# A change to a kernel

A Trainium2 kernel in raw Bass. Each change is traced through the code before it is run; then its result is given, and at the end why.

## The inputs

From the reference program:

~~~python
kernel_name = 'mk_adaln_d1_jaxref_r4_8f7cc7'
_drawn_inputs = setup_inputs
def setup_inputs(seed: int=0):
    np.random.seed(seed)
    _w = jnp.asarray
    def _L0_attn_setup():
        import jax, jax.numpy as jnp
        import numpy as np
        import math
        DIM = 256
        H = 16
        DK = DIM // H
        SEG = 128
        NN = 2
        DIL = 4
        B, L = (2, 2048)
        def _attn(q, k, v):
            scores = jnp.einsum('bshqd,bshkd->bshqk', q, k) / math.sqrt(q.shape[-1])
            a = jax.nn.softmax(scores, axis=-1)
            return jnp.einsum('bshqk,bshkd->bshqd', a, v)
        key = jax.random.key(seed)
        ks = jax.random.split(key, 9)
        scale = 1.0 / math.sqrt(DIM)
        def lin(k):
            return jax.random.normal(k, (DIM, DIM), jnp.float32) * scale
        return {'x': jax.random.normal(ks[0], (B, L, DIM), jnp.float32), 'Wq': lin(ks[1]), 'bq': jnp.zeros((DIM,), jnp.float32), 'Wk': lin(ks[2]), 'bk': jnp.zeros((DIM,), jnp.float32), 'Wv': lin(ks[3]), 'bv': jnp.zeros((DIM,), jnp.float32), 'Wo': lin(ks[4]), 'bo': jnp.zeros((DIM,), jnp.float32)}
    _L0_attn_in = _L0_attn_setup()
    def _L0_ffn_setup():
        import jax, jax.numpy as jnp
        import numpy as np
        B, N, D, E, R, K = (4, 512, 256, 8, 64, 2)
        key = jax.random.key(seed)
        ks = jax.random.split(key, 5)
        scale = 0.02
        return {'x': jax.random.normal(ks[0], (B, N, D), dtype=jnp.float32), 'gate_w': jax.random.normal(ks[1], (D, E), dtype=jnp.float32) * scale, 'Wu': jax.random.normal(ks[2], (E, D, R), dtype=jnp.float32) * scale, 'Wv': jax.random.normal(ks[3], (E, D, R), dtype=jnp.float32) * scale, 'Wo': jax.random.normal(ks[4], (E, R, D), dtype=jnp.float32) * scale}
    _L0_ffn_in = _L0_ffn_setup()
    _L0_c = _w((lambda *s: np.random.randn(*s).astype(np.float32) * 0.05)(8, 256))
    _L0_wmod = _w((lambda *s: np.random.randn(*s).astype(np.float32) * 0.05)(256, 6 * 256) * 256 ** (-0.5))
    _d = {'L0_attn_x': _L0_attn_in['x'], 'L0_attn_Wq': _L0_attn_in['Wq'], 'L0_attn_bq': _L0_attn_in['bq'], 'L0_attn_Wk': _L0_attn_in['Wk'], 'L0_attn_bk': _L0_attn_in['bk'], 'L0_attn_Wv': _L0_attn_in['Wv'], 'L0_attn_bv': _L0_attn_in['bv'], 'L0_attn_Wo': _L0_attn_in['Wo'], 'L0_attn_bo': _L0_attn_in['bo'], 'L0_ffn_gate_w': _L0_ffn_in['gate_w'], 'L0_ffn_Wu': _L0_ffn_in['Wu'], 'L0_ffn_Wv': _L0_ffn_in['Wv'], 'L0_ffn_Wo': _L0_ffn_in['Wo'], 'L0_c': _L0_c, 'L0_wmod': _L0_wmod}
    _x0 = _d['L0_attn_x']
    _d['L0_attn_x'] = jax.random.normal(jax.random.fold_in(jax.random.key(seed), 1), (8, 2048, 256), dtype=_x0.dtype)
    del _x0
    return _d
def setup_inputs(seed=0):
    import zlib
    import numpy as np
    out = dict(_drawn_inputs(seed))
    spreads = {'L0_attn_bq': (0.0, 0.8),
     'L0_attn_bk': (0.0, 0.8),
     'L0_attn_bv': (0.0, 0.1),
     'L0_attn_bo': (0.0, 0.332)}
    factors = {'L0_ffn_gate_w': 8.0, 'L0_ffn_Wu': 8.0, 'L0_ffn_Wv': 8.0, 'L0_ffn_Wo': 8.0}
    for name, (base, spread) in spreads.items():
        noise = np.random.default_rng([zlib.crc32(name.encode()), seed]).standard_normal(out[name].shape)
        drawn = base * np.exp(spread * noise) if base else spread * noise
        out[name] = jnp.asarray(drawn.astype(out[name].dtype))
    for name, factor in factors.items():
        out[name] = (out[name] * factor).astype(out[name].dtype)
    return out
~~~

## The kernel

This version passes the check below. Parts that the changes do not touch are left out, as marked.

~~~python
from contextlib import ExitStack
import concourse.bass as bass
from concourse import mybir
ALU = mybir.AluOpType
ACT = mybir.ActivationFunctionType
AX_X = mybir.AxisListType.X
F32 = mybir.dt.float32
F32R = mybir.dt.float32r
BF16 = mybir.dt.bfloat16
U32 = mybir.dt.uint32
P = 128
DIM = 256
CH = DIM // P
HEADS = 16
DK = DIM // HEADS
HP = HEADS // CH
DIL = 4
ND = P // DIL
NG = 5
NEXP, RANK = 8, 64
ER = NEXP * RANK
EPS = 1e-5
PLACES = 2 * 8 + 2
OWN = NG - 1
STACK = 6 * DK
# ... lines 26 to 28 left out
VW = DK + 1
HC = 32
OW = 4 * VW + HC
# ... lines 32 to 45 stand in the diff
    if not (isinstance(value, int) and value <= 0):
        eng.wait_ge(sem, value)
def wait_apart(eng, sem, value, passed):
    if not (isinstance(value, int) and value <= 0):
        eng.wait_ge(sem, value)
        eng.sem_inc(passed, 1)
def adaln_block(nc, x, wq, bq, wk, bk, wv, bv, wo, bo, gate_w, w_up, w_gate, w_down, c, wmod, out):
    batches, length, _ = x.shape
    segs = length // P
# ... lines 55 to 58 left out
    x_pairs = x.rearrange("b (s i p) d -> (b s) p i d", i=2, p=P)
    out_pairs = out.rearrange("b (s i p) d -> (b s) p i d", i=2, p=P)
    ctx = ExitStack()
    with ctx:
        def sb(name, shape, dt=F32):
            return ctx.enter_context(nc.sbuf_tensor(name, shape, dt))
        def sem(name):
            return ctx.enter_context(nc.semaphore(name))
        vseg_words = ND * HEADS * VW
        v_scr = nc.dram_tensor("v_scr", [batches * (segs + 4), ND, HEADS * VW], F32, kind="Internal").ap()
        g_scr = nc.dram_tensor("g_scr", [batches, 3 * DIM], F32, kind="Internal").ap()
# ... lines 70 to 72 left out
        w_hi = sb("w_hi", [P, 5120], F32R)
        w_lo = sb("w_lo", [P, 5120], F32R)
        gatew = sb("gatew", [P, CH, NEXP])
        bqk = sb("bqk", [P, 2, CH])
        bv_bc = sb("bv_bc", [P, DIM])
        modT = sb("modT", [P, 4 * CH * batches + 1])
        onehot = sb("onehot", [P, NG], F32)
        cT = sb("cT", [P, CH, batches])
        sT_c = sb("sT_c", [P, CH, batches])
        QS = sb("QS", [P, RING, HP, CH, 2 * P], BF16)
        KS = sb("KS", [P, RING, HP, CH, 2 * P], BF16)
        KD = sb("KD", [P, HP * CH, PLACES, ND], BF16)
        v_ring = sb("v_ring", [P, RING, 2 * HEADS * VW + 16])
# ... lines 86 to 88 left out
        v_blk = sb("v_blk", [P, 2, HEADS, 4, VW])
        probs = sb("probs", [P, PROBS, CH, 2, P])
# ... lines 91 to 96 left out
        o_grp = sb("o_grp", [P, HEADS, NG, DK])
        o_sum = sb("o_sum", [P, 2, HEADS, DK])
        x_in = sb("x_in", [P, 2, 2, DIM])
# ... lines 100 to 132 left out
        y32 = sb("y32", [P, 2, DIM])
        sT_hi = sb("sT_hi", [P, 2, 4, P], F32R)
        sT_lo = sb("sT_lo", [P, 2, 4, P], F32R)
# ... lines 136 to 142 stand in the diff
        ps_d = [ctx.enter_context(nc.psum_tensor(f"ps_d{n}", [P, 512], F32)) for n in range(2)]
# ... lines 144 to 149 stand in the diff
        setup_v = sem("setup_v")
        setup_p = sem("setup_p")
        setup_a = sem("setup_a")
        setup_t = sem("setup_t")
        x_loaded = sem("x_loaded")
# ... lines 155 to 177 left out
        rs1_done = sem("rs1_done")
# ... lines 179 to 183 left out
        qk_split = sem("qk_split")
# ... lines 185 to 191 left out
        norm_done = sem("norm_done")
# ... lines 193 to 219 left out
        own_nm = sem("own_nm")
# ... lines 221 to 229 left out
        def rows_of(t, pair):
            if isinstance(pair, int):
                return t[pair]
            return t[bass.ds(pair, 1)].rearrange("a p i d -> (a p) i d")
# ... lines 234 to 241 left out
        def _(sp):
            loads = 0
            def const_load(dst, src, loaded=const_in):
                sp.dma_start(dst, src).then_inc(loaded, 16)
# ... lines 246 to 272 stand in the diff
                        staged(2048 + 1024 * n + 512 * k, 512).rearrange("p (e r) -> p e r", e=NEXP),
# ... lines 274 to 291 stand in the diff
                for a in range(2):
                    row = STACK + a * NG
# ... lines 294 to 299 stand in the diff
                dst = (QS, KS)[n]
                for blk, part in enumerate((Q_PARTS, K_PARTS)[n]):
                    sp.dma_start(dst[blk * DK:(blk + 1) * DK, u, :, :, :].rearrange("c j k t -> c j (k t)"),
                                 parts[:, n, part, :]).then_inc(stack_in[n], 16)
            def load_x(p, u):
                wait_apart(sp, x_loaded, 16 * p, settled)
                wait_apart(sp, xT_done, p - 1, settled)
                sp.dma_start(x_in[:, u % 2, :, :], rows_of(x_pairs, p)).then_inc(x_loaded, 16)
# ... lines 308 to 313 stand in the diff
                    sp.dma_start(x_res[:, (u + 1) % 2, :, :], rows_of(x_pairs, p - 1)).then_inc(res_loaded, 16)
                    sp.dma_start(gates[:, (u + 1) % 2, :],
                                 bass.AP(g_scr.tensor, seq_of(p - 1) * (3 * DIM), [[0, P], [1, 3 * DIM]])
                                 ).then_inc(res_loaded, 16)
                if on(p):
                    wait_apart(sp, v_out, 16 * done(p + 1), settled)
                    wait_apart(sp, vblk_done, 2 * p, settled)
                    load_near_v(1, v_slot(p) + 1)
                if on(p + 1):
                    wait_apart(sp, v_out, 16 * done(p + 2), settled)
                    wait_apart(sp, vblk_done, 2 * p + 1, settled)
# ... lines 325 to 335 left out
                if on(p - 2):
                    wait_apart(sp, res_done, p - 1, settled)
                    sp.dma_start(rows_of(out_pairs, p - 2), x_res[:, u % 2, :, :]).then_inc(stored, 16)
                if on(p + 3):
                    wait_apart(sp, v_out, 16 * (p + 3), settled)
                    wait_apart(sp, v_evac, p + 4, settled)
                    at = v_slot(p + 3)
# ... lines 343 to 348 stand in the diff
            def load_near_v(i, slot):
# ... lines 350 to 357 stand in the diff
            for n in range(2):
                sp.wait_ge(m_in[n], 32 * pairs)
                sp.wait_ge(stack_in[n], 96 * pairs)
        @block.tensor
        def _(pe):
            def split_mm(dst, stat, mov, first, last):
                (s_hi, s_lo), (m_hi, m_lo) = stat, mov
                nc.tensor.matmul(dst, s_hi, m_hi, start=first, stop=False)
                nc.tensor.matmul(dst, s_hi, m_lo, start=False, stop=False)
# ... lines 367 to 390 stand in the diff
                    for use in before:
                        wait(pe, *use)
            def x_transposed(p, u):
                pe.wait_ge(ln1_done, p + 1)
                bank_left(p, (s2_done, 2 * done(p - 5)), (qk_evac, 2 * done(p - 1)))
                for k in range(CH):
                    for i in range(2):
                        mm = nc.tensor.transpose(ps_d[0][:, (2 * k + i) * P:(2 * k + i + 1) * P],
                                                 x_in[:, u % 2, i, k * P:(k + 1) * P], ident[:, :])
                mm.then_inc(xT_done, 1)
            def down(p, i):
# ... lines 402 to 404 left out
                for e in range(4):
                    mm = split_mm(ps_d[1][:, i * DIM:(i + 1) * DIM], (sT_hi[:, i, e, :], sT_lo[:, i, e, :]),
                                  w(4096 + e * DIM, DIM), e == 0, e == 3)
                if i == 1:
                    mm.then_inc(down_done, 1)
            def maxima_transposed(p, i):
# ... lines 411 to 416 left out
                for a in range(2):
                    mm = nc.tensor.transpose(maxT[:, a * 64:(a + 1) * 64].bitcast(BF16),
                                             mparts[:, a, :, :].rearrange("p g h -> p (g h)"), identb[:, :])
                mm.then_inc(mT_done, 1)
            def experts_transposed(p, i):
# ... lines 422 to 426 left out
                for e in range(4):
                    mm = nc.tensor.transpose(ps_d[1][:, e * P:(e + 1) * P], s_act[:, i, e * P:(e + 1) * P],
                                             ident[:, :])
# ... lines 430 to 435 stand in the diff
                    for kk in range(CH):
                        mm = split_mm(ps_d[0][:, k * 2 * P:(k + 1) * 2 * P],
                                      w(512 * n + kk * DIM + k * P, P),
                                      (h_hi[:, kk, :], h_lo[:, kk, :]), kk == 0, kk == CH - 1)
                mm.then_inc(qkv_done, 1)
            def project_v(p):
                bank_left(p, (sT_split, 2 * done(p - 5)), (oT_split, done(p - 5)), (v_evac, p))
                for i in range(2):
                    for kk in range(CH):
                        mm = split_mm(ps_d[1][:, i * DIM:(i + 1) * DIM],
                                      (h_hi[:, kk, i * P:(i + 1) * P], h_lo[:, kk, i * P:(i + 1) * P]),
                                      w(1024 + kk * DIM, DIM), kk == 0, kk == CH - 1)
                mm.then_inc(qkv_done, 1)
            def o_transposed(p):
                pe.wait_ge(osum_done, 2 * p + 2)
                bank_left(p, (v_evac, done(p + 4)), (sT_split, 2 * done(p - 1)))
                for k in range(CH):
                    for i in range(2):
                        mm = nc.tensor.transpose(
# ... lines 455 to 474 left out
            def gate_logits(p):
                pe.wait_ge(g_evac, p + 1)
                for i in range(2):
                    for kk in range(CH):
                        mm = nc.tensor.matmul(lgts[:, i * NEXP:(i + 1) * NEXP], g32[:, kk, i * P:(i + 1) * P],
                                              gatew[:, kk, :], start=(kk == 0), stop=(kk == CH - 1))
                mm.then_inc(lg_done, 1)
            def experts_up(p, i, n):
# ... lines 483 to 489 left out
                for kk in range(CH):
                    mm = split_mm(ps_d[1 - n][:, :],
                                  (g_hi[:, kk, i * P:(i + 1) * P], g_lo[:, kk, i * P:(i + 1) * P]),
                                  w(2048 + 1024 * n + 512 * kk, ER), kk == 0, kk == CH - 1)
                mm.then_inc(uv_done, 1)
            def near_keys(rows, j, k, r):
# ... lines 496 to 504 stand in the diff
                    pe.wait_ge(kd_done, min(2 * p + 3, 2 * pairs) if isinstance(p, int) else 2 * p + 3)
                if t == HP:
                    pe.wait_ge(kd_done, 2 * done(p + 1))
                wait(pe, max_done, 16 * p + t - 1)
                bank = ps_m[t % 2]
                own = slice(i * P, (i + 1) * P)
                for k in range(CH):
                    q = QS[0:STACK, u, j, k, own]
                    nc.tensor.matmul(bank[:, 2 * k * P:(2 * k + 1) * P], q, KS[0:STACK, u, j, k, own],
                                     start=True, stop=True)
                    mm = nc.tensor.matmul(bank[:, (2 * k + 1) * P:(2 * k + 2) * P], q,
                                          near_keys(STACK, j, k, 2 * u + i), start=True, stop=True)
# ... lines 517 to 522 stand in the diff
                bank = ps_s[t % 2]
                own = slice(i * P, (i + 1) * P)
                for k in range(CH):
                    q = QS[0:ROWS, u, j, k, own]
                    nc.tensor.matmul(bank[:, 2 * k * P:(2 * k + 1) * P], KS[0:ROWS, u, j, k, own], q,
                                     start=True, stop=True)
                    mm = nc.tensor.matmul(bank[:, (2 * k + 1) * P:(2 * k + 2) * P],
                                          near_keys(ROWS, j, k, 2 * u + i), q, start=True, stop=True)
                mm.then_inc(ss_done, 1)
            def probs_times_v(p, u, t):
# ... lines 533 to 542 left out
                for k in range(CH):
                    at = (2 * (t % 2) + k) * OW
                    pr = probs[:, t % PROBS, k, :, :]
                    mm = nc.tensor.matmul(bank[:, at:at + 4 * VW], pr[:, 1, :],
                                          v_blk[:, i, k * HP + j, :, :].rearrange("p g w -> p (g w)"),
                                          start=True, stop=True)
                    if n == 7:
                        mm = nc.tensor.matmul(bank[:, at + 4 * VW:at + NG * VW], pr[:, 0, :],
                                              v_own[:, u, i, k * HP + j, :], start=True, stop=True)
                if t % 2 and n < 7:
                    for h in range(4):
                        half, k = divmod(h, CH)
                        v = v_own[:, u, i, k * HP + j - 1 + half, 0:1]
                        mm = nc.tensor.matmul(bank[h * HC:(h + 1) * HC, 512 - P:512], view(v, [(1, HC)]),
                                              probs[:, (t - 1 + half) % PROBS, k, 0, :], start=True, stop=True)
                mm.then_inc(av_done, 1)
            def own_transposed(p, n):
                pe.wait_ge(own_evac, 7 * p + n + 1)
                nc.tensor.transpose(view(ps_o[n % 2][:, 4 * VW:4 * VW + 1], [(OW, 4), (1, HC)]),
                                    own_sb[:, n % 2, :], ident[:, :]).then_inc(own_back, 1)
            def step(p, u):
                for t in range(16):
                    if t in (0, 2) and on(p - 2):
# ... lines 566 to 571 stand in the diff
                        maxima_transposed(p, 1)
                    if t == 5 and on(p - 1):
                        o_transposed(p - 1)
# ... lines 575 to 603 left out
        @block.scalar
        def _(act):
            act.wait_ge(mods_in, 16 * MOD_LOADS)
# ... lines 607 to 623 stand in the diff
                for k in range(CH):
                    ins = nc.scalar.activation(full[:, k, :], ps_d[0][:, k * 2 * P:(k + 1) * 2 * P],
                                               ACT.Identity, scale=mod(n, k, p), bias=mod(n + 1, k, p))
# ... lines 627 to 640 left out
            def v_blocks(p, i):
                act.wait_ge(vdil_in[i], 32 * (p + 1))
                wait(act, av_done, 16 * (p - 1) + 8 * i + 8)
                for g in range(4):
                    rows = slice(g * ND, (g + 1) * ND)
# ... lines 646 to 681 left out
            def tanh_u(p, i):
                act.wait_ge(uv_done, 4 * p + 2 * i + 1)
                wait(act, s1_done, 2 * p + i)
                nc.scalar.activation(th[:, :], ps_d[1][:, :], ACT.Tanh, scale=0.5).then_inc(th_done, 1)
            def step(p, u):
                for t in range(16):
                    if t == 0 and on(p - 1):
                        own_copy(p - 1, 6)
                    if t >= 4 and t % 2 == 0 and on(p):
                        own_copy(p, (t - 4) // 2)
                    if t == 4 and on(p):
# ... lines 693 to 698 stand in the diff
                        act.wait_ge(xT_done, p + 4)
                        wait(act, qkv_done, 3 * (p + 3))
                        modulated(p + 3, 0, h32, h_hi, h_full).then_inc(h_evac, 1)
# ... lines 702 to 737 left out
        def _(dve):
            setup = [0]
            def setup_inc(ins):
                ins.then_inc(setup_v, 1)
                setup[0] += 1
                dve.wait_ge(setup_v, setup[0])
            setup_inc(nc.vector.memset(v_own[:, :, :, :, DK:VW], 1.0))
            setup_inc(nc.vector.memset(v_ring[:, :, 2 * HEADS * VW:2 * HEADS * VW + 16], 0.0))
            dve.wait_ge(setup_a, 1)
# ... lines 747 to 793 stand in the diff
                wait_apart(dve, own, at + 2, settled)
                for i in range(2):
                    nc.vector.bn_aggr(mv[:, i, :], st[:, i, :]).then_inc(own, 1)
                dve.wait_ge(own, at + 4)
                wait(dve, free_sem, free_val)
                nc.vector.tensor_scalar(ve[:, :], mv[:, :, 1], EPS, None, ALU.add).then_inc(done, 1)
            def norm1_stats(p, u):
                dve.wait_ge(x_loaded, 16 * (p + 1))
                layer_norm_stats(lambda i: x_in[:, u % 2, i, :], st1, mv1, ve1, rs1_done, p, own_ln1, 4 * p, ln1_var)
            def norm1(p, u):
                dve.wait_ge(rs1_done, p + 1)
# ... lines 805 to 903 left out
            def gated_u(p, i):
                dve.wait_ge(th_done, 2 * p + i + 1)
                wait(dve, sT_done, 2 * (p - 1) + i + 1)
                nc.vector.scalar_tensor_tensor(out=s_act[:, i, :], in0=th[:, :], scalar=1.0, in1=ps_d[1][:, :],
                                               op0=ALU.add, op1=ALU.mult).then_inc(s1_done, 1)
            def gated_v(p, i):
                dve.wait_ge(s1_done, 2 * p + i + 1)
                dve.wait_ge(uv_done, 4 * p + 2 * i + 2)
                nc.vector.tensor_tensor(s_act[:, i, :], s_act[:, i, :], ps_d[0][:, :], ALU.mult).then_inc(s2_done, 1)
            def experts_out(p, u):
                dve.wait_ge(down_done, p + 1)
                wait(dve, res_done, p)
                nc.vector.tensor_tensor(y32[:, :, :], ps_d[1][:, :].rearrange("p (i d) -> p i d", i=2),
                                        view(gates[:, u % 2, DIM:DIM + 1], [(0, 2), (1, DIM)]),
                                        ALU.mult).then_inc(y_done, 1)
            def low_part(dst, full, high, done):
                nc.vector.tensor_tensor(dst, full, high.bitcast(F32), ALU.subtract).then_inc(done, 1)
            def flat(t):
                return t.rearrange("p k t -> p (k t)")
            def s_low(p, i):
                dve.wait_ge(sT_evac, 2 * p + i + 1)
# ... lines 925 to 930 stand in the diff
                        max_parts(p, 1)
                    if t in (0, 2) and on(p - 2):
                        s_low(p - 2, t // 2)
# ... lines 934 to 967 left out
                        maxima(p + 1, t)
                    if t == 1 and on(p - 1):
# ... lines 970 to 986 stand in the diff
                                        channel_multiplier=1).then_inc(setup_p, 1)
                count += 1
                pool.wait_ge(setup_p, count)
            assert count == ONEHOT_READY
            for m in (ident, identb):
                nc.gpsimd.affine_select(out=m[:, :], in_=m[:, :], compare_op=ALU.not_equal, fill=1.0, base=0,
# ... lines 993 to 1002 stand in the diff
                high, mid, low = (parts[:, n, s, :] for s in range(3))
                at = 2 * (2 * p + n)
                nc.gpsimd.tensor_tensor(x32, x32, high, ALU.subtract).then_inc(own_qk, 1)
                wait_apart(pool, own_qk, at + 1, settled)
                nc.gpsimd.tensor_scalar(mid, x32, 1.0, 0.0, ALU.mult, ALU.add).then_inc(own_qk, 1)
                pool.wait_ge(own_qk, at + 2)
                nc.gpsimd.tensor_tensor(low, x32, mid, ALU.subtract).then_inc(qk_split, 1)
            def sum_groups(p, i):
                pool.wait_ge(norm_done, 8 * p + 4 * i + 4)
                wait(pool, oT_done, p)
                at = 2 * (2 * p + i)
                o = o_grp
                nc.gpsimd.tensor_tensor(o[:, :, 0:2, :], o[:, :, 0:2, :], o[:, :, 2:4, :],
                                        ALU.add).then_inc(own_os, 1)
                pool.wait_ge(own_os, at + 1)
                nc.gpsimd.tensor_tensor(o_sum[:, i, :, :], o[:, :, 0, :], o[:, :, 1, :],
                                        ALU.add).then_inc(own_os, 1)
                pool.wait_ge(own_os, at + 2)
                nc.gpsimd.tensor_tensor(o_sum[:, i, :, :], o_sum[:, i, :, :], o[:, :, 4, :],
                                        ALU.add).then_inc(osum_done, 1)
# ... lines 1023 to 1031 left out
            def last_sum(p, u):
                pool.wait_ge(y_done, p + 1)
                nc.gpsimd.tensor_tensor(x_res[:, u % 2, :, :], x_res[:, u % 2, :, :], y32[:, :, :],
                                        ALU.add).then_inc(res_done, 1)
# ... lines 1036 to 1038 left out
            def step(p, u):
                for t in range(16):
                    if t == 0 and on(p - 2):
                        expert_weight(p - 2, 1)
                    if t == 1 and on(p + 3):
                        pool.wait_ge(h_evac, p + 4)
                        wait(pool, qkv_done, 3 * (p + 3))
                        nc.gpsimd.tensor_tensor(flat(h_lo), flat(h32), flat(h_hi).bitcast(F32),
                                                ALU.subtract).then_inc(h_split, 1)
                    if t == 2 and on(p - 1):
                        sum_groups(p - 1, 1)
                    if t == 3 and on(p - 1):
                        pool.wait_ge(res_loaded, 32 * p)
                        r = (u + 1) % 2
                        nc.gpsimd.tensor_tensor(x_res[:, r, :, :], x_res[:, r, :, :],
                                                view(gates[:, r, 2 * DIM:2 * DIM + 1], [(0, 2), (1, DIM)]),
# ... lines 1055 to 1060 stand in the diff
                        inv_std(ve2, rs2, ln2_var, p - 1, rs2_done)
                    if t == 10 and on(p - 2):
                        last_sum(p - 2, u)
# ... lines 1064 to 1082 left out
    for i, (shape, dtype) in enumerate(_OUTS):
# ... lines 1084 to 1089 left out
~~~

## The check

Each version is built for the chip and then run in the instruction-level simulator with its race detector on. The run must end, and the outputs must be finite and agree with the reference within bounds. A version can fail by a data race, a semaphore race, a deadlock, NaN or inf, wrong values, a read of memory that it has not written, or a refusal by the build. The simulator fills memory that was never written with NaN and refuses most reads of bytes that still belong to an earlier tile.

## Change 1, to the kernel above

~~~diff
--- before.py
+++ after.py
@@ -32,14 +32,18 @@
 RING = 4
 PROBS = 4
 MOD_LOADS = 3
-CONST_LOADS = 31
+QKV_LOADS = 8
+CONST_LOADS = 24
 SILU_READY = 3
-GATES_READY = 14
-WEIGHTS_READY = 19
-SETUP_V = 29
-SETUP_A = 22
-ONEHOT_READY = 7
-SETUP_P = 12
+QKV_READY = 8
+MODS_READY = 10
+WEIGHTS_READY = 14
+SETUP_V = 31
+SETUP_A = 6
+ONEHOT_READY = 6
+KD_CLEAR = 10
+BLOCKS_CLEAR = 11
+SETUP_P = 13
 def view(ap, dims):
     return bass.AP(ap.tensor, ap.offset, [ap.ap[0]] + [list(d) for d in dims])
 def wait(eng, sem, value):
@@ -136,7 +140,8 @@
         gates8 = view(o_grp[0:batches, 0, 0, 0:1], [(1, 3 * DIM)])
         bo8 = view(o_grp[0:batches, 12, 0, 0:1], [(1, DIM)])
         gtmp = view(x_res[0:batches, 0, 0, 0:1], [(2 * DIM, 2), (1, 2 * DIM)])
-        stage = view(KS[:, 0, 0, 0, 0:2 * P].bitcast(F32), [(1, 8192)])
+        stage = view(QS[:, 0, 0, 0, 0:2 * P].bitcast(F32), [(1, 8192)])
+        stage_o = view(probs[:, 0, 0, 0, 0:1], [(1, 512)])
         ps_m = [ctx.enter_context(nc.psum_tensor(f"ps_m{n}", [P, 512], F32)) for n in range(2)]
         ps_s = [ctx.enter_context(nc.psum_tensor(f"ps_s{n}", [P, 512], F32)) for n in range(2)]
         ps_o = [ctx.enter_context(nc.psum_tensor(f"ps_o{n}", [P, 512], F32)) for n in range(2)]
@@ -144,6 +149,7 @@
         lgts = ps_d[0][:, 0:2 * NEXP]
         maxT = ps_d[0][0:NG * HEADS, 0:P]
         mods_in = sem("mods_in")
+        qkv_in = sem("qkv_in")
         const_in = sem("const_in")
         gates_out = sem("gates_out")
         pads_out = sem("pads_out")
@@ -246,27 +252,24 @@
                 return 1
             def staged(at, n):
                 return stage[:, at:at + n]
+            wmod_by_rows = wmod.rearrange("(k p) n -> p k n", p=P)
+            stage_mod = staged(5120, 3072).rearrange("p (k n) -> p k n", k=CH)
             with nc.allow_non_contiguous_dma(reason="small constants, once"):
                 for k in range(CH):
                     const_load(cT[:, k, :], c[:, k * P:(k + 1) * P].rearrange("b p -> p b"), mods_in)
-            const_load(staged(5120, 3072).rearrange("p (k n) -> p k n", k=CH),
-                       wmod.rearrange("(k p) n -> p k n", p=P), mods_in)
+            const_load(stage_mod[:, :, 0:2 * DIM], wmod_by_rows[:, :, 0:2 * DIM], mods_in)
+            sp.dma_start(x_in[:, 0, :, :], rows_of(x_pairs, 0)).then_inc(x_loaded, 16)
+            for n, w in enumerate((wq, wk, wv)):
+                const_load(staged(512 * n, 512).rearrange("p (k n) -> p k n", k=CH),
+                           w.rearrange("(k p) n -> p k n", p=P), qkv_in)
             with nc.allow_non_contiguous_dma(reason="small constants, once"):
                 for n, b in enumerate((bq, bk)):
                     for k in range(CH):
-                        loads += const_load(bqk[:, n, k:k + 1],
-                                            bass.AP(b.tensor, k * P, [[1, DK], [DK, HP], [1, 1]]))
-            loads += const_load(bo8[:, :], bass.AP(bo.tensor, 0, [[0, batches], [1, DIM]]))
-            loads += const_load(bv_bc[:, :], bass.AP(bv.tensor, 0, [[0, P], [1, DIM]]))
-            loads += const_load(gatew[:, :, :], gate_w.rearrange("(k p) e -> p k e", p=P))
-            for n, w in enumerate((wq, wk, wv)):
-                loads += const_load(staged(512 * n, 512).rearrange("p (k n) -> p k n", k=CH),
-                                    w.rearrange("(k p) n -> p k n", p=P))
-            for j in range(HP):
-                for k in range(CH):
-                    row = (2 * j + k) % HP * DK
-                    loads += const_load(stage[row:row + DK, 1536 + (j // 4) * DIM:1536 + (j // 4 + 1) * DIM],
-                                        wo[(k * HP + j) * DK:(k * HP + j + 1) * DK, :])
+                        const_load(bqk[:, n, k:k + 1],
+                                   bass.AP(b.tensor, k * P, [[1, DK], [DK, HP], [1, 1]]), qkv_in)
+            const_load(bv_bc[:, :], bass.AP(bv.tensor, 0, [[0, P], [1, DIM]]), qkv_in)
+            sp.wait_ge(x_loaded, 16)
+            sp.dma_start(x_in[:, 1, :, :], rows_of(x_pairs, 1)).then_inc(x_loaded, 16)
             for n, w in enumerate((w_up, w_gate)):
                 for k in range(CH):
                     loads += const_load(
@@ -274,18 +277,21 @@
                         w[:, k * P:(k + 1) * P, :].rearrange("e p r -> p e r"))
             loads += const_load(staged(4096, 1024).rearrange("p (k n) -> p k n", k=4),
                                 w_down.rearrange("e r n -> (e r) n").rearrange("(k p) n -> p k n", p=P))
+            loads += const_load(stage_mod[:, :, 2 * DIM:6 * DIM], wmod_by_rows[:, :, 2 * DIM:6 * DIM])
+            for j in range(HP):
+                for k in range(CH):
+                    row = (2 * j + k) % HP * DK
+                    loads += const_load(stage_o[row:row + DK, (j // 4) * DIM:(j // 4 + 1) * DIM],
+                                        wo[(k * HP + j) * DK:(k * HP + j + 1) * DK, :])
+            loads += const_load(bo8[:, :], bass.AP(bo.tensor, 0, [[0, batches], [1, DIM]]))
+            loads += const_load(gatew[:, :, :], gate_w.rearrange("(k p) e -> p k e", p=P))
             assert loads == CONST_LOADS
-            sp.wait_ge(setup_v, GATES_READY)
-            sp.dma_start(g_scr, gates8[:, :]).then_inc(gates_out, 16)
-            sp.wait_ge(setup_p, 1)
-            for b in range(batches):
-                for e in (0, segs + 2):
-                    at = b * (segs + 4) + e
-                    sp.dma_start(v_scr[at:at + 2, :, :].rearrange("s j w -> (s j) w"),
-                                 v_blk[0:2 * ND, 0, 0:4, :, :].rearrange("p a g w -> p (a g w)"),
-                                 ).then_inc(pads_out, 16)
-            sp.wait_ge(gates_out, 16)
-            sp.wait_ge(pads_out, 32 * batches)
+            sp.wait_ge(setup_p, BLOCKS_CLEAR)
+            for e in (0, segs + 2):
+                sp.dma_start(bass.AP(v_scr.tensor, e * vseg_words,
+                                     [[HEADS * VW, 2 * ND], [(segs + 4) * vseg_words, batches], [1, HEADS * VW]]),
+                             view(v_blk[0:2 * ND, 0, 0, 0, 0:1], [(0, batches), (1, HEADS * VW)])
+                             ).then_inc(pads_out, 16)
             def maxima(pair, u, i):
                 wait_apart(sp, mT_evac, 2 * pair + i + 1, settled)
                 wait_apart(sp, m_in[i], 32 * pair, settled)
@@ -294,6 +300,10 @@
                     sp.dma_start(QS[row:row + NG, u, :, :, i * P:(i + 1) * P].rearrange("g j k q -> g (j k) q"),
                                  mT[0:NG * HEADS, a, :]).then_inc(m_in[i], 16)
             def stacks(pair, u, n):
+                if pair == 1 and n == 0:
+                    sp.wait_ge(setup_v, WEIGHTS_READY)
+                if pair == 2 and n == 0:
+                    sp.wait_ge(setup_v, SETUP_V)
                 wait_apart(sp, qk_split, 2 * pair + n + 1, settled)
                 wait_apart(sp, ss_done, 16 * (pair - RING + 1), settled)
                 wait_apart(sp, stack_in[n], 96 * pair, settled)
@@ -308,6 +318,10 @@
             def step(p, u):
                 if RING <= p < pairs - RING:
                     load_x(p + 4, u)
+                if p == 1:
+                    sp.wait_ge(gates_out, 16)
+                if p == -1:
+                    sp.wait_ge(pads_out, 32)
                 if on(p - 1):
                     wait_apart(sp, res_loaded, 32 * (p - 1), settled)
                     wait_apart(sp, stored, 16 * (p - 2), settled)
@@ -343,6 +357,8 @@
                     sp.dma_start(
                         bass.AP(v_scr.tensor, at * vseg_words, [[HEADS * VW, ND], [vseg_words, 2], [1, HEADS * VW]]),
                         v_own[0:P:DIL, a, :, :, :].rearrange("p i h w -> p i (h w)")).then_inc(v_out, 16)
+                if p == -1:
+                    sp.dma_start(g_scr, gates8[:, :]).then_inc(gates_out, 16)
             def neighbours(slot):
                 return bass.AP(v_scr.tensor, (slot - 2) * vseg_words,
                                [[3 * vseg_words, 2], [HEADS * VW, ND], [1, HEADS * VW]])
@@ -350,8 +366,6 @@
                 for half in range(2):
                     sp.dma_start(v_dil[half * 2 * ND:(half + 1) * 2 * ND, i, :],
                                  neighbours(slot + half)).then_inc(vdil_in[i], 16)
-            load_x(0, 0)
-            load_x(1, 1)
             run_steps(sp, step)
             sp.wait_ge(stored, 16 * pairs)
             sp.wait_ge(v_out, 16 * pairs)
@@ -367,24 +381,27 @@
                 return nc.tensor.matmul(dst, s_lo, m_hi, start=False, stop=last)
             def w(at, n):
                 return w_hi[:, at:at + n], w_lo[:, at:at + n]
+            mods = stage[:, 5120:8192].rearrange("p (k n) -> p k n", k=CH)
+            def modulations(first):
+                for n, m in ((0, 1), (1, 0)) if first else ((2, 4), (3, 3)):
+                    for k in range(CH):
+                        at = (n * CH + k) * batches
+                        for kk in range(CH):
+                            col = m * DIM + k * P
+                            mm = nc.tensor.matmul(ps_m[0][:, at:at + batches], mods[:, kk, col:col + P],
+                                                  sT_c[:, kk, :], start=(kk == 0), stop=(kk == CH - 1))
+                mm.then_inc(setup_t, 1)
+            def gate_rows():
+                for n, m in enumerate((2, 5)):
+                    for kk in range(CH):
+                        mm = nc.tensor.matmul(ps_m[1][0:batches, n * DIM:(n + 1) * DIM], sT_c[:, kk, :],
+                                              mods[:, kk, m * DIM:(m + 1) * DIM],
+                                              start=(kk == 0), stop=(kk == CH - 1))
+                mm.then_inc(setup_t, 1)
             pe.wait_ge(setup_a, 2)
             pe.wait_ge(mods_in, 16 * MOD_LOADS)
-            mods = stage[:, 5120:8192].rearrange("p (k n) -> p k n", k=CH)
-            for n, m in enumerate((1, 0, 4, 3)):
-                for k in range(CH):
-                    at = (n * CH + k) * batches
-                    for kk in range(CH):
-                        col = m * DIM + k * P
-                        nc.tensor.matmul(ps_d[0][:, at:at + batches], mods[:, kk, col:col + P], sT_c[:, kk, :],
-                                         start=(kk == 0), stop=(kk == CH - 1))
-            for n, m in enumerate((2, 5)):
-                for kk in range(CH):
-                    mm = nc.tensor.matmul(ps_d[1][0:batches, n * DIM:(n + 1) * DIM], sT_c[:, kk, :],
-                                          mods[:, kk, m * DIM:(m + 1) * DIM], start=(kk == 0), stop=(kk == CH - 1))
-            mm.then_inc(setup_t, 1)
-            pe.wait_ge(const_in, 16 * CONST_LOADS)
-            pe.wait_ge(setup_v, WEIGHTS_READY)
-            pe.wait_ge(setup_p, SETUP_P)
+            modulations(True)
+            pe.wait_ge(setup_p, KD_CLEAR)
             def bank_left(p, last, *before):
                 wait(pe, *last)
                 if not 2 * RING <= p < pairs - 2 * RING:
@@ -430,6 +447,8 @@
                 mm.then_inc(sT_done, 1)
             def project(p, n):
                 pe.wait_ge(h_split, p + 1)
+                if p == 0 and n == 0:
+                    pe.wait_ge(setup_v, QKV_READY)
                 if n == 1:
                     bank_left(p, (mT_evac, 2 * done(p - 3)), (qk_evac, 2 * p + 1))
                 for k in range(CH):
@@ -496,9 +515,8 @@
                 return KD[0:rows, 2 * j + k, 2 * r:2 * r + 4, :].rearrange("p s n -> p (s n)")
             def scores_for_max(p, u, t):
                 i, j = divmod(t, HP)
-                if t == 0 and isinstance(p, int) and p == 0:
+                if t == 0 and p == 0:
                     pe.wait_ge(setup_v, SETUP_V)
-                    pe.wait_ge(setup_a, SETUP_A)
                 if t == 0:
                     pe.wait_ge(stack_in[0], 96 * (p + 1))
                     pe.wait_ge(stack_in[1], 96 * (p + 1))
@@ -517,6 +535,9 @@
                 mm.then_inc(sm_done, 1)
             def scores_for_exp(p, u, t):
                 i, j = divmod(t, HP)
+                if t == 0 and p == 0:
+                    pe.wait_ge(setup_a, SETUP_A)
+                    pe.wait_ge(const_in, 16 * CONST_LOADS)
                 if j == 0:
                     pe.wait_ge(m_in[i], 32 * (p + 1))
                 wait(pe, exp_done, 16 * p + t - 1)
@@ -566,6 +587,10 @@
                         experts_transposed(p - 2, t // 2)
                     if t == 1 and on(p + 3):
                         x_transposed(p + 3, (u + 3) % RING)
+                    if t == 2 and p == -2:
+                        pe.wait_ge(const_in, 16 * CONST_LOADS)
+                        modulations(False)
+                        gate_rows()
                     if t == 4 and on(p + 3):
                         project_v(p + 3)
                     if t == 4 and on(p):
@@ -607,17 +632,15 @@
             nc.scalar.activation(sT_c[:, :, :], cT[:, :, :], ACT.Tanh, scale=0.5).then_inc(setup_a, 1)
             act.wait_ge(setup_v, SILU_READY)
             nc.scalar.activation(sT_c[:, :, :], sT_c[:, :, :], ACT.Copy, scale=0.5).then_inc(setup_a, 1)
-            act.wait_ge(setup_p, SETUP_P)
-            for place in range(PLACES):
-                near = place % 4
-                nc.scalar.activation(KD[STACK:P, :, place, :],
-                                     view(QS[STACK:P, 0, 0, 0, 0:1], [(2 * P, HEADS), (1, ND)]),
+            def near_rows(near):
+                nc.scalar.activation(KD[STACK:P, :, near:PLACES:4, :],
+                                     view(v_ring[STACK:P, 0, 2 * HEADS * VW:2 * HEADS * VW + 1],
+                                          [(0, HEADS), (0, (PLACES - near + 3) // 4), (0, ND)]),
                                      ACT.Identity, bias=onehot[STACK:P, near:near + 1]).then_inc(setup_a, 1)
-            act.wait_ge(setup_v, WEIGHTS_READY)
-            for i in range(2):
-                nc.scalar.activation(view(KS[STACK:P, RING - 1, 0, 0, i * P:i * P + 1], [(2 * P, HEADS), (1, P)]),
-                                     view(QS[STACK:P, RING - 1, 0, 0, i * P:i * P + 1], [(2 * P, HEADS), (1, P)]),
-                                     ACT.Identity, bias=onehot[STACK:P, OWN:NG]).then_inc(setup_a, 1)
+            act.wait_ge(setup_p, KD_CLEAR)
+            for near in range(2):
+                near_rows(near)
+            act.wait_ge(setup_v, MODS_READY)
             def mod(n, k, pair):
                 return modT[:, bass.ds((n * CH + k) * batches + seq_of(pair), 1)]
             def modulated(p, n, full, high, full_done):
@@ -693,6 +716,9 @@
                         max_evac(p, 1)
                     if t == 4 and on(p + 3):
                         high_copy(p + 3, 0)
+                    if t == 15 and p == -3:
+                        for near in range(2, 4):
+                            near_rows(near)
                     if t in (0, 2) and on(p - 2):
                         s_copy(p - 2, t // 2)
                     if t == 1 and on(p + 3):
@@ -747,47 +773,56 @@
             setup_inc(nc.vector.scalar_tensor_tensor(out=sT_c[:, :, :], in0=sT_c[:, :, :], scalar=1.0,
                                                      in1=cT[:, :, :], op0=ALU.add, op1=ALU.mult))
             assert setup[0] == SILU_READY
-            dve.wait_ge(setup_t, 1)
-            half = CH * batches
-            for n in range(4):
-                setup_inc(nc.vector.tensor_scalar(modT[:, n * half:(n + 1) * half],
-                                                  ps_d[0][:, n * half:(n + 1) * half],
-                                                  1.0 if n % 2 == 0 else 0.0, None, ALU.add))
-            raw = gates8[:, 0:2 * DIM]
-            setup_inc(nc.vector.tensor_copy(raw, ps_d[1][0:batches, :]))
-            setup_inc(nc.vector.tensor_scalar(gtmp[:, 0, :], raw, 0.25, None, ALU.max))
-            setup_inc(nc.vector.scalar_tensor_tensor(out=gtmp[:, 0, :], in0=raw, scalar=0.0, in1=gtmp[:, 0, :],
-                                                     op0=ALU.is_ge, op1=ALU.mult))
-            setup_inc(nc.vector.tensor_scalar(gtmp[:, 1, :], raw, -0.25, None, ALU.min))
-            setup_inc(nc.vector.scalar_tensor_tensor(out=gtmp[:, 1, :], in0=raw, scalar=0.0, in1=gtmp[:, 1, :],
-                                                     op0=ALU.is_lt, op1=ALU.mult))
-            setup_inc(nc.vector.tensor_tensor(raw, gtmp[:, 0, :], gtmp[:, 1, :], ALU.add))
-            dve.wait_ge(const_in, 16 * CONST_LOADS)
-            setup_inc(nc.vector.tensor_tensor(gates8[:, 2 * DIM:3 * DIM], gates8[:, 0:DIM], bo8[:, :], ALU.mult))
-            assert setup[0] == GATES_READY
             by_channel = view(stage[:, 0:1], [(P, 2 * CH * CH), (1, DK), (DK, HP)])
-            rest = slice(2 * CH * DIM, 5120)
+            values = slice(2 * CH * DIM, 3 * CH * DIM)
             def ordered(w):
                 return w[:, 0:2 * CH * DIM].rearrange("p (b c j) -> p b c j", c=DK, j=HP)
-            setup_inc(nc.vector.tensor_copy(ordered(w_hi), by_channel))
-            setup_inc(nc.vector.tensor_tensor(ordered(w_lo), by_channel, ordered(w_hi).bitcast(F32), ALU.subtract))
-            setup_inc(nc.vector.tensor_copy(w_hi[:, rest], stage[:, rest]))
-            setup_inc(nc.vector.tensor_tensor(w_lo[:, rest], stage[:, rest], w_hi[:, rest].bitcast(F32),
-                                              ALU.subtract))
-            setup_inc(nc.vector.tensor_scalar(bqk[:, 0, :], bqk[:, 0, :], 0.25, None, ALU.mult))
-            assert setup[0] == WEIGHTS_READY
-            dve.wait_ge(setup_p, SETUP_P)
-            def ones():
-                for u in range(RING - 1):
-                    for i in range(2):
-                        setup_inc(nc.vector.tensor_scalar(
-                            view(KS[STACK:P, u, 0, 0, i * P:i * P + 1], [(2 * P, HEADS), (1, P)]),
-                            view(QS[STACK:P, u, 0, 0, i * P:i * P + 1], [(2 * P, HEADS), (1, P)]),
-                            onehot[STACK:P, OWN:NG], None, ALU.add))
-                dve.wait_ge(pads_out, 32 * batches)
+            def low(at, raw):
+                n = raw.shape[-1]
+                return nc.vector.tensor_tensor(w_lo[:, at:at + n], raw, w_hi[:, at:at + n].bitcast(F32), ALU.subtract)
+            def qkv_weights():
+                dve.wait_ge(qkv_in, 16 * QKV_LOADS)
+                setup_inc(nc.vector.tensor_copy(ordered(w_hi), by_channel))
+                setup_inc(nc.vector.tensor_tensor(ordered(w_lo), by_channel, ordered(w_hi).bitcast(F32),
+                                                  ALU.subtract))
+                setup_inc(nc.vector.tensor_copy(w_hi[:, values], stage[:, values]))
+                setup_inc(low(2 * CH * DIM, stage[:, values]))
+                setup_inc(nc.vector.tensor_scalar(bqk[:, 0, :], bqk[:, 0, :], 0.25, None, ALU.mult))
+                assert setup[0] == QKV_READY
+            def modulations(first):
+                half = CH * batches
+                for n in range(2) if first else range(2, 4):
+                    setup_inc(nc.vector.tensor_scalar(modT[:, n * half:(n + 1) * half],
+                                                      ps_m[0][:, n * half:(n + 1) * half],
+                                                      1.0 if n % 2 == 0 else 0.0, None, ALU.add))
+            def other_weights():
+                dve.wait_ge(const_in, 16 * CONST_LOADS)
+                rest = slice(2048, 5120)
+                setup_inc(nc.vector.tensor_copy(w_hi[:, 1536:2048], stage_o))
+                setup_inc(nc.vector.tensor_copy(w_hi[:, rest], stage[:, rest]))
+                setup_inc(low(1536, stage_o))
+                setup_inc(low(2048, stage[:, rest]))
+                assert setup[0] == WEIGHTS_READY
+            def gate_rows():
+                raw = gates8[:, 0:2 * DIM]
+                setup_inc(nc.vector.tensor_copy(raw, ps_m[1][0:batches, :]))
+                setup_inc(nc.vector.tensor_scalar(gtmp[:, 0, :], raw, 0.25, None, ALU.max))
+                setup_inc(nc.vector.scalar_tensor_tensor(out=gtmp[:, 0, :], in0=raw, scalar=0.0, in1=gtmp[:, 0, :],
+                                                         op0=ALU.is_ge, op1=ALU.mult))
+                setup_inc(nc.vector.tensor_scalar(gtmp[:, 1, :], raw, -0.25, None, ALU.min))
+                setup_inc(nc.vector.scalar_tensor_tensor(out=gtmp[:, 1, :], in0=raw, scalar=0.0, in1=gtmp[:, 1, :],
+                                                         op0=ALU.is_lt, op1=ALU.mult))
+                setup_inc(nc.vector.tensor_tensor(raw, gtmp[:, 0, :], gtmp[:, 1, :], ALU.add))
+                setup_inc(nc.vector.tensor_tensor(gates8[:, 2 * DIM:3 * DIM], gates8[:, 0:DIM], bo8[:, :], ALU.mult))
+            def own_rows():
+                dve.wait_ge(setup_p, SETUP_P)
+                for u in range(RING):
+                    rows = KS[STACK:P, u, :, :, :].rearrange("p j k t -> p (j k t)")
+                    setup_inc(nc.vector.tensor_scalar(rows, rows, onehot[STACK:P, OWN:NG], None, ALU.add))
+            def block_sums():
+                dve.wait_ge(pads_out, 32)
                 for g in range(4):
                     setup_inc(nc.vector.memset(v_blk[g * ND:(g + 1) * ND, :, :, g, DK:VW], 4.0))
-                assert setup[0] == SETUP_V, setup[0]
             def layer_norm_stats(src, st, mv, ve, free_sem, free_val, own, at, done):
                 for i in range(2):
                     nc.vector.bn_stats(st[:, i, :], src(i)).then_inc(own, 1)
@@ -925,6 +960,15 @@
                 low_part(flat(sT_lo[:, i, :, :]), ps_d[1][:, :], flat(sT_hi[:, i, :, :]), sT_split)
             def step(p, u):
                 for t in range(16):
+                    if t == 15 and p == -3:
+                        other_weights()
+                    if t == 15 and p == -2:
+                        dve.wait_ge(setup_t, 3)
+                        modulations(False)
+                        gate_rows()
+                        own_rows()
+                        block_sums()
+                        assert setup[0] == SETUP_V
                     if t == 0 and on(p - 2):
                         gated_v(p - 2, 1)
                     if t == 0 and on(p):
@@ -970,17 +1014,19 @@
                         normalise(p - 1, 7)
             norm1_stats(0, 0)
             norm1(0, 0)
-            ones()
+            qkv_weights()
+            dve.wait_ge(setup_t, 1)
+            modulations(True)
+            assert setup[0] == MODS_READY
             run_steps(dve, step)
         @block.gpsimd
         def _(pool):
-            nc.gpsimd.memset(v_blk[:, :, :, :, :], 0.0).then_inc(setup_p, 1)
             nc.gpsimd.memset(onehot[:, :], 0.0).then_inc(setup_p, 1)
             nc.gpsimd.memset(ident[:, :], 0.0).then_inc(setup_p, 1)
             nc.gpsimd.memset(identb[:, :], 0.0).then_inc(setup_p, 1)
             nc.gpsimd.memset(neg_half[:, :], -0.5).then_inc(setup_p, 1)
-            pool.wait_ge(setup_p, 5)
-            count = 5
+            pool.wait_ge(setup_p, 4)
+            count = 4
             for a in range(2):
                 nc.gpsimd.affine_select(out=onehot[STACK:P, :], in_=onehot[STACK:P, :], compare_op=ALU.not_equal,
                                         fill=1.0, base=-a * NG, pattern=[[-1, NG]],
@@ -993,10 +1039,13 @@
                                         pattern=[[-1, P]], channel_multiplier=1).then_inc(setup_p, 1)
             nc.gpsimd.iota(iota8[:, :], pattern=[[1, NEXP]], base=0, channel_multiplier=0,
                            allow_small_or_imprecise_dtypes=True).then_inc(setup_p, 1)
-            nc.gpsimd.memset(view(QS[:, 0, 0, 0, 0:2 * P].bitcast(F32), [(1, 8192)]), 0.0).then_inc(setup_p, 1)
-            nc.gpsimd.memset(view(KD[:, 0, 0, 0:2].bitcast(F32), [(1, HEADS * PLACES * ND // 2)]),
+            nc.gpsimd.memset(view(KD[0:STACK, 0, 0, 0:2].bitcast(F32), [(PLACES * ND // 2, HEADS), (1, 3 * ND // 2)]),
                              0.0).then_inc(setup_p, 1)
-            pool.wait_ge(setup_p, SETUP_P)
+            nc.gpsimd.memset(v_blk[:, :, :, :, :], 0.0).then_inc(setup_p, 1)
+            def clear_own_rows(first):
+                nc.gpsimd.memset(view(KS[STACK:P, first, 0, 0, 0:2].bitcast(F32), [(1, 4096)]),
+                                 0.0).then_inc(setup_p, 1)
+            pool.wait_ge(setup_p, BLOCKS_CLEAR)
             def qk_parts(p, n):
                 pool.wait_ge(qk_high, 2 * p + n + 1)
                 x32 = qk32[:, n, :, :].rearrange("p k t -> p (k t)")
@@ -1055,6 +1104,10 @@
                                                 ALU.add).then_inc(xb_done, 1)
                     if t == 4 and on(p + 4):
                         inv_std(ve1, rs1, ln1_var, p + 4, rs1_done)
+                    if t == 7 and p in (-4, -2):
+                        pool.wait_ge(*((rs1_done, 1) if p == -4 else (qk_split, 4)))
+                        clear_own_rows(p + 4)
+                        pool.wait_ge(setup_p, SETUP_P if p == -2 else SETUP_P - 1)
                     if t in (4, 6) and on(p + 3):
                         qk_parts(p + 3, (t - 4) // 2)
                     if t == 8 and on(p - 1):
~~~

### Trace

1. The diff in order.
 - Constants: new counts for `setup_v`, `setup_a`, `setup_p`, `const_in` and `qkv_in`.
 - `stage` moves from KS to QS. `stage_o` (512 words of `probs`) is new, and so is semaphore `qkv_in`.
 - SP: loads are reordered and split, the x loads move earlier, and the pads take two DMAs from `v_blk`. The waits on `GATES_READY`, `gates_out` and `pads_out` leave the preamble.
 - `stacks`: waits for pairs 1 and 2. SP `step`: `gates_out` wait at p = 1, `pads_out` wait at p = -1, and the `g_scr` store at the end of p = -1.
 - PE: modulations in two parts on `ps_m[0]`, gate rows on `ps_m[1]`, and later waits.
 - ACT: `near_rows` writes KD rows 96 to 127 from the zero tail of `v_ring`.
 - DVE: setup is split into functions run before the steps and at p = -3 and p = -2.
 - Pool: smaller KD clear, KS own rows cleared at p = -4 and p = -2.

2. Counts.
 - `const_in`: 4 + 1 + 1 + 16 + 1 + 1 = 24. `qkv_in`: 3 + 4 + 1 = 8. `mods_in`: 2 + 1 = 3.
 - `setup_v`: 3, +5 = 8, +2 = 10, +4 = 14, +2 + 7 + 4 + 4 = 31.
 - `setup_a`: 2 + 2 + 2 = 6.
 - `setup_p`: 4, +2 = 6, +2 + 1 = 9, KD 10, `v_blk` 11, two KS clears 13.
 - `setup_t`: 1, 2, 3, and DVE waits for 3. All agree.

3. QS staging. One ring slot is 16 * 256 bf16 = 2048 words. QKV weights sit in slot 0, up/gate in slot 1, down and the start of wmod in slot 2, the rest of wmod in slot 3. Can a stack DMA overwrite live staging?
 - Pair 0 follows `project(0, 0)`, which waits for `QKV_READY`.
 - Pair 1 waits for 14, after `other_weights`.
 - Pair 2 waits for 31, and DVE got there through `dve.wait_ge(setup_t, 3)`, so PE has read wmod.
 Those guards close slots 0 to 3.

4. QS rows 106 to 127 keep staging bits and are no longer cleared. `scores_for_exp` reads `QS[0:ROWS]`, and the definition of `ROWS` is left out. The maxima DMAs fill rows 96 to 105. No printed line shows a read beyond them.

5. `stage_o`: `probs` holds 2048 words and 512 are used. Row ranges and columns `(j // 4) * DIM` fill [128, 512], which becomes `w_hi[:, 1536:2048]`, the old position. The first exp results follow PE's wait on `SETUP_V`, hence the weight reads. `low(2048, stage[:, rest])` covers 3072 words. Sound.

6. Modulations. The first part uses m = 1, 0, columns 0 to 511, under `mods_in`. The second uses 4 and 3, gates 2 and 5, columns from 512, after `pe.wait_ge(const_in, 16 * CONST_LOADS)`. Does PE's second write to bank `ps_m[0]` collide with DVE's first read? PE projects pair 0 only after `h_split`, which follows ACT's `h_evac`, and ACT had passed `MODS_READY`. The first read is complete. DVE's second read waits for `setup_t` 3, and `scores_for_max(0)` waits for 31 before it reuses either bank.

7. KD. A head has 18 * 32 bf16 = 288 words, and the clear takes 48, which is places 0 to 2. `near_keys` takes places 2r to 2r+3, and `neighbours` names segments slot-2, slot+1, slot-1, slot+2. For r = 0 the absent segments are places 0 and 2; place 1 is segment 1 and place 3 segment 2. For r = 1 only place 2 is absent. Later places carry real segments, and the lines that write them are unchanged. `near_rows` counts are 5, 5, 4, 4, matching the stepped slices for near = 0 to 3. The zero tail was written before ACT passed `SILU_READY`.

8. KS own rows. `clear_own_rows(0)` covers 4096 words, slots 0 and 1; `clear_own_rows(2)` covers 2 and 3. Pool's wait for `qk_split` 4 at p = -2 is met by its own `qk_parts` at t = 4 and 6. `own_rows` waits for 13, then adds in place element for element. Stack DMAs use partitions 0 to 95, so nothing overlaps.

9. Pads. The destination has 64 rows of 272 words with batch step 20 * `vseg_words`, and the source repeats 272 zero words eight times, which the Trainium skill's DMA page allows for a source. Slots 0, 1, 18 and 19 are covered. `sp.wait_ge(pads_out, 32)` at p = -1 precedes the near loads printed there, and `block_sums` waits for the same 32. ACT's `v_blocks` waits for `vdil_in`, whose DMA SP issues after the clear.

10. Gates. `gates8` is `o_grp[0:batches, 0, 0, 0:1]` with 768 words, so it occupies partitions 0 to 7 of `o_grp`. Is the store ordered after its producer? SP passes `SETUP_V` in `stacks(2, ...)`; that call's place is in left-out lines. RING = 4 and pool's `qk_parts(p + 3)` suggest step -1, before the store.

11. Is the store's read of `gates8` finished before `o_grp` is reused? The old text had `sp.wait_ge(gates_out, 16)` before any step. The new text issues `sp.dma_start(g_scr, gates8[:, :])` at the end of SP's step -1, and the only printed wait is under `if p == 1:`. Pair 0's normalised groups go to `o_grp`: `sum_groups` reads it after `norm_done >= 8 * p + 4 * i + 4`, and `normalise(p - 1, 7)` is the last of eight, in the next step. So the first ones of pair 0 run in DVE's step 0.

12. Can SP's step 1 lie before that write? The inputs of pair 0, i = 0 come from earlier SP work: the near values are loaded at SP p = -1 under `on(p + 1)`, and i = 1 comes at p = 0. The maxima DMAs signal `m_in`. None of these waits on `gates_out`. A chain through a later SP DMA proves issue of the store, not its completion: the Trainium skill's DMA page says DMAs on one queue need their completion semaphore for order. Printed code follows that elsewhere, waiting on `stored` before `x_res` is reloaded. The body of `normalise` is left out, but it is unchanged and the old program had no need for a `gates_out` wait there.

13. Other users. The gate load at SP p = 1 does follow `gates_out`. `gtmp` in `x_res` is finished by `SETUP_V`, before residuals load. Tests such as `p == -3` on a loop value depend on `run_steps`, which is left out. The x loads keep 16 then 32 apart. No cycle appears: DVE's setup at p = -2 needs only DMAs already issued, PE at t = 2 and pool at t = 7.

14. Weighing: counts, staging, banks and clears hold. The weak place is the `g_scr` store, which reads partitions 0 to 7 of `o_grp` while DVE's step 0 writes pair 0's groups there, with the completion wait only at SP's p = 1. In practice the store would end long before, so values would be right, but nothing printed orders the two. The forecast is a data race on `o_grp`, with some doubt from the unseen `normalise` lines.

Verdict before the run: it fails with a data race (chance of passing: 42 in 100).

### Result

The version failed with a data race.

~~~text
RaceCondition: Single-core race (core 0)
WRITE(o_grp) without proper synchronization with prior op READ(o_grp) that updates gates_out to 16, but this WRITE only waited on gates_out >= 0. The prior op is SDMA packets on HWDGE queue of SP (qSPDynamicHW) engines 0,1,2,3,4,5,6,7 (#85 on engine 0).
Prior Instruction I-188 :  SP DMACopy out=[dt.float32@g_scr_set:[[768, 8], [1, 768]]] in=[dt.float32@o_grp_set:[[1280, 8], [1, 768]]] queue=qSPDynamicHW mode=Copy oob_is_err=True cce_op=AluOpType.bypass single_packet=False ant_dge_precooked=True  update:S[gates_out]+=16
Current Instruction I-40821 : DVE TensorTensor wait:S[own_nm]>=1 out=[dt.float32@o_grp_set:[[1280, 128], [1, 320]]] in=[dt.float32@ps_o0_set:[[512, 128], [100, 4], [17, 5], [1, 16]], dt.float32@rsum_set:[[40, 128], [1, 20], [0, 16]]] op=AluOpType.mult  update:S[norm_done]++1
~~~

## Trying a fix

Step 11 found it: the prior READ is the `g_scr` store, I-188, whose completion takes `gates_out` to 16; the DVE WRITE I-40821 counted only 0. DVE needs a wait for 16 after `max_parts(0, 1)`, likely ahead of every normalise; no other printed reader lacks one.

~~~diff
--- before.py
+++ after.py
@@ -974,4 +974,6 @@
                     if t == 0 and on(p):
                         max_parts(p, 1)
+                        if p == 0:
+                            dve.wait_ge(gates_out, 16)
                     if t in (0, 2) and on(p - 2):
                         s_low(p - 2, t // 2)
~~~

The wait puts the store's completion ahead of all later DVE writes to `o_grp`, and pool's accesses follow through `norm_done`. No count changes. The risk is a deadlock, if left-out lines make SP need later DVE work of step 0 before it issues the store; its printed step -1 waits suggest none. A second fault hidden behind this race remains possible, but the odds favour a pass. Chance of passing: 84 in 100.

The patched version passed the check.

The run confirms that the wait removes the reported race and that SP can issue the store without DVE's later step 0 work; it was not run on a chip. The patch cures the fault. It gives up a possible overlap: any DVE work of step 0 between the new wait and the first write to `o_grp` now also waits for the store. Just before pair 0's first normalisation would do. "likely ahead of every normalise" was a guess at left-out lines; the pass bears it out.

## Why change 1 failed

The deciding rule is that a writer must be ordered after the reads of an earlier DMA of the same bytes. A wait for the DMA's full completion count gives that order, and the message shows a DVE write that had counted only 0 on `gates_out`. The early `sp.wait_ge(gates_out, 16)`, ahead of SP's step loop, protected these bytes before. Whether a chip would be harmed is unclear: the Trainium skill's DMA page lets a later descriptor's completion on one engine and queue prove earlier reads finished, but no printed chain is shown to cover all eight engines.

The trace in hindsight. The forecast was right, and step 11 decided it. The result settles the doubts left in steps 11 and 12 about the unseen `normalise` lines, and the patched version's pass settles the one in step 10. Step 12 is incomplete: it cites the DMA page's rule on completion semaphores, but this store is a reader of `o_grp`, and a later descriptor's completion on the same engine and queue can prove that earlier reads finished. That leaves the chip question open, but not the checker's. Steps 4, 10, 12 and 13 lean on left-out lines; step 7's "Later places carry real segments" and step 14's "In practice the store would end long before" are guesses. The recounted numbers, 24, 8, 31, 6 and 13 among them, hold.

To carry over. When a change moves a DMA that reads a buffer, or moves the wait for its completion, list every later writer of those bytes, under any view. Check that each is ordered after the DMA's reads, and not merely that the consumer of the DMA's output is. The full completion count gives this order; so does a chain through the write of a later packet on every ring that the DMA uses.
